# Relational layer: fp8 neighbour masks packed four to a word, row-per-partition layout for x and out, an OR-based fallback test, and the bf16 split shared between the Vector engine and GpSimd

A Trainium2 kernel in raw Bass, reviewed for correctness before it was run.

## The reference

~~~python
import numpy as np
import jax
import jax.numpy as jnp
def _softmax(x, axis=-1):
    return jax.nn.softmax(x, axis=axis)
def _gelu(x):
    return jax.nn.gelu(x, approximate=True)
def _silu(x):
    return jax.nn.silu(x)
def _sigmoid(x):
    return jax.nn.sigmoid(x)
def _layernorm(x, axis=-1, eps=1e-05):
    m = jnp.mean(x, axis=axis, keepdims=True)
    v = jnp.var(x, axis=axis, keepdims=True)
    return (x - m) / jnp.sqrt(v + eps)
def _scatter_add(tgt, idx, src, axis=0):
    return tgt.at[idx].add(src)
def _segment_sum(src, seg, n):
    return jax.ops.segment_sum(src, seg, n)
kernel_name = 'mk_adj_resnorm_d1_adj_r2_f619af'
def setup_inputs(seed: int=0):
    np.random.seed(seed)
    _w = jnp.asarray
    def _rec_inputs():
        import jax
        import jax.numpy as jnp
        _gk = jax.random.key(seed)
        x = -0.0002928 + 1 * jax.random.normal(jax.random.fold_in(_gk, 1), (8, 1024, 128), jnp.float32)
        _w = (1.0 + jnp.arange(1024, dtype=jnp.float32)) ** (-0.5)
        _w = _w / _w.mean()
        _pij = jnp.clip(0.015625 * _w[:, None] * _w[None, :], 0.0, 1.0)
        _a = jax.random.uniform(jax.random.fold_in(_gk, 2), (8, 1024, 1024)) < _pij
        adj = _a.astype(jnp.int32)
        return (x, adj)
    x, adj = _rec_inputs()
    def _L0_gnn_setup():
        import jax, jax.numpy as jnp
        import numpy as np
        B, N, D_IN, D_OUT, R = (8, 1024, 128, 128, 4)
        key = jax.random.key(seed)
        k1, k2, k3, k4 = jax.random.split(key, 4)
        x = jax.random.normal(k1, (B, N, D_IN), dtype=jnp.float32)
        adj = jnp.zeros((1,), dtype=jnp.float32)
        relation = jax.random.randint(k2, (B, N, N), 0, R + 1, dtype=jnp.int32)
        weight = jax.random.normal(k3, (R, D_IN, D_OUT), dtype=jnp.float32) * 0.05
        bias = jax.random.normal(k4, (D_OUT,), dtype=jnp.float32) * 0.05
        return {'x': x, 'adj': adj, 'relation': relation, 'weight': weight, 'bias': bias}
    _L0_gnn_all = _L0_gnn_setup()
    _L0_gnn_in = {k: v for k, v in _L0_gnn_all.items() if k in ('adj', 'weight', 'bias')}
    del _L0_gnn_all
    return {'x': x, 'adj': adj, 'L0_gnn_adj': _L0_gnn_in['adj'], 'L0_gnn_weight': _L0_gnn_in['weight'], 'L0_gnn_bias': _L0_gnn_in['bias']}
def reference(x, adj, L0_gnn_adj, L0_gnn_weight, L0_gnn_bias):
    import jax
    import jax.numpy as jnp
    def _L0_gnn_ref(x, adj, relation, weight, bias):
        import jax, jax.numpy as jnp
        import numpy as np
        B, N, D_IN, D_OUT, R = (8, 1024, 128, 128, 4)
        rel_ids = jnp.arange(1, weight.shape[0] + 1, dtype=relation.dtype)
        masks = (relation[None] == rel_ids[:, None, None, None]).astype(x.dtype)
        h = jnp.einsum('rbnm,bmd->rbnd', masks, x)
        y = jnp.einsum('rbnd,rdo->bno', h, weight)
        return y + bias
    x = _layernorm(x + _L0_gnn_ref(x, L0_gnn_adj, adj, L0_gnn_weight, L0_gnn_bias), axis=-1)
    return x
_drawn_inputs = setup_inputs
def setup_inputs(seed=0):
    import zlib
    import numpy as np
    out = dict(_drawn_inputs(seed))
    spreads = {}
    factors = {}
    for name, (base, spread) in spreads.items():
        noise = np.random.default_rng([zlib.crc32(name.encode()), seed]).standard_normal(out[name].shape)
        drawn = base * np.exp(spread * noise) if base else spread * noise
        out[name] = jnp.asarray(drawn.astype(out[name].dtype))
    for name, factor in factors.items():
        out[name] = (out[name] * factor).astype(out[name].dtype)
    return out
~~~

## The kernel before

This version passed the check below.

~~~python
import concourse.bass as bass
from concourse import mybir
from contextlib import ExitStack
Q = 4
LANES = 32
WORD = 2
HALVES = 2
PARTS = 3
SHARP = 20.0
def relational_layer(nc, x, adj, weight, bias, out):
    fp32, bf16, fp16 = mybir.dt.float32, mybir.dt.bfloat16, mybir.dt.float16
    i32, u32 = mybir.dt.int32, mybir.dt.uint32
    ALU, ACT, AX = mybir.AluOpType, mybir.ActivationFunctionType, mybir.AxisListType
    B, N, D = x.shape
    R = weight.shape[0]
    P = Q * LANES
    MQ = N // Q
    J = MQ // (WORD * LANES)
    TILES = J * WORD
    ROWS = N // HALVES
    G = ROWS // LANES
    PIECES = 2
    GP = G // PIECES
    NADJ = 4
    EPS = 1e-5
    CHUNKS = HALVES * B
    x_q = x.rearrange("b (q j k e) d -> b q k j (e d)", q=Q, j=J, k=LANES, e=WORD)
    out_q = out.rearrange("b (q j k e) d -> b q k j (e d)", q=Q, j=J, k=LANES, e=WORD)
    adj_q = adj.rearrange("b (h t k e) (q m) -> b h q e k t m", h=HALVES, k=LANES, e=WORD, q=Q)
    ctx = ExitStack()
    with ctx:
        def sb(name, shape, dt):
            return ctx.enter_context(nc.sbuf_tensor(name, shape, dt))
        def pb(name, shape, dt):
            return ctx.enter_context(nc.psum_tensor(name, shape, dt))
        def sem(name):
            return ctx.enter_context(nc.semaphore(name))
        adj_sb = sb("adj_sb", [P, NADJ, G, MQ], i32)
        mask = sb("mask", [P, 2, G, MQ], fp16)
        maskT = sb("maskT", [P, 2, G, J, LANES, WORD], fp16)
        x_sb = sb("x_sb", [P, 2, J, WORD * D], fp32)
        x_rest = sb("x_rest", [P, TILES * D], fp32)
        x_part = sb("x_part", [P, 2, PARTS, TILES, D], bf16)
        x_bias = sb("x_bias", [P, 2, TILES, D], fp32)
        h_sb = sb("h_sb", [P, 2, TILES, P], fp32)
        h_all = sb("h_all", [P, R, TILES, P], fp32)
        w_sb = sb("w_sb", [P, R, D], fp32)
        bias_sb = sb("bias_sb", [P, D], fp32)
        s_sb = sb("s_sb", [P, 2, TILES, D], fp32)
        stats = sb("stats", [P, 2, TILES, 6], fp32)
        small = sb("small", [P, 8, TILES], fp32)
        power = sb("power", [P, TILES], fp32)
        quarter = sb("quarter", [P, TILES], fp32)
        scale = sb("scale", [P, 2, TILES], fp32)
        shift = sb("shift", [P, 2, TILES], fp32)
        out_sb = sb("out_sb", [P, 2, TILES, D], fp32)
        sums = sb("sums", [P, 2, HALVES * PIECES], fp32)
        most = sb("most", [P, HALVES * PIECES], fp32)
        most_1 = sb("most_1", [P, 1], fp32)
        above = sb("above", [P, 1], fp32)
        scratch = sb("scratch", [P, 1], fp32)
        ones = sb("ones", [P, 1], fp32)
        flag = sb("flag", [1, 1], i32)
        minus_sharp = sb("minus_sharp", [P, 1], fp32)
        h_ps = pb("h_ps", [P, 2 * HALVES, ROWS], fp32)
        y_ps = pb("y_ps", [P, 2, TILES, D], fp32)
        const_loaded = sem("const_loaded")
        const_set = sem("const_set")
        x_loaded = [sem(f"x_loaded{s}") for s in range(2)]
        adj_loaded = [sem(f"adj_loaded{s}") for s in range(NADJ)]
        masked = sem("masked")
        tallied = sem("tallied")
        transposed = sem("transposed")
        x_split = sem("x_split")
        split_step = sem("split_step")
        biased = sem("biased")
        multiplied = sem("multiplied")
        h_copied = sem("h_copied")
        projected = sem("projected")
        added = sem("added")
        statistics = sem("statistics")
        scaled = sem("scaled")
        scale_step = sem("scale_step")
        normed = sem("normed")
        stored = [sem(f"stored{s}") for s in range(2)]
        flag_step = sem("flag_step")
        flag_counted = sem("flag_counted")
        flag_ready = sem("flag_ready")
        g_loaded = sem("g_loaded")
        g_split = sem("g_split")
        g_split_step = sem("g_split_step")
        g_masked = sem("g_masked")
        g_transposed = sem("g_transposed")
        g_multiplied = sem("g_multiplied")
        g_h_copied = sem("g_h_copied")
        g_projected = sem("g_projected")
        g_added = sem("g_added")
        g_statistics = sem("g_statistics")
        g_scaled = sem("g_scaled")
        g_scale_step = sem("g_scale_step")
        g_normed = sem("g_normed")
        g_stored = sem("g_stored")
        def load_adj(eng, b, hf, slot, quadrants, done):
            for q in quadrants:
                for e in range(WORD):
                    eng.dma_start(adj_sb[q * LANES:(q + 1) * LANES, slot].rearrange("p (t e) m -> p e t m", e=WORD)[:, e],
                                  adj_q[b, hf, q, e]).then_inc(done, 16)
        def load_x(eng, b, slot, done):
            for q in range(Q):
                eng.dma_start(x_sb[q * LANES:(q + 1) * LANES, slot], x_q[b, q]).then_inc(done, 16)
        def store(eng, b, slot, done):
            for q in range(Q):
                eng.dma_start(out_q[b, q], out_sb[q * LANES:(q + 1) * LANES, slot]
                              .rearrange("p (j e) d -> p j (e d)", j=J)).then_inc(done, 16)
        def split_x(pool, slot, step, step_base, split_done, bias_done):
            xs = x_sb[:, slot].rearrange("p j (e d) -> p (j e d)", e=WORD)
            xt = x_sb[:, slot].rearrange("p j (e d) -> p (j e) d", e=WORD)
            part = [x_part[:, slot, n].rearrange("p t d -> p (t d)") for n in range(PARTS)]
            nc.gpsimd.tensor_tensor(scratch[:, :], ones[:, :], ones[:, :], ALU.mult)
            nc.gpsimd.tensor_copy(part[0], xs).then_inc(step, 1)
            pool.wait_ge(step, step_base + 1)
            nc.gpsimd.tensor_tensor(x_rest[:, :], xs, part[0], ALU.subtract).then_inc(step, 1)
            pool.wait_ge(step, step_base + 2)
            nc.gpsimd.tensor_tensor(scratch[:, :], ones[:, :], ones[:, :], ALU.mult)
            nc.gpsimd.tensor_copy(part[1], x_rest[:, :]).then_inc(step, 1)
            pool.wait_ge(step, step_base + 3)
            nc.gpsimd.tensor_tensor(part[2], x_rest[:, :], part[1], ALU.subtract).then_inc(split_done, 1)
            nc.gpsimd.tensor_tensor(x_bias[:, slot], xt, bias_sb[:, :].unsqueeze(1).to_broadcast([P, TILES, D]),
                                    ALU.add).then_inc(bias_done, 1)
        def row_scales(pool, slot, step, base, done):
            st = stats[:, slot]
            even, odd, m2_even, m2_odd = st[:, :, 1], st[:, :, 4], st[:, :, 2], st[:, :, 5]
            a = [small[:, n] for n in range(8)]
            nc.gpsimd.tensor_tensor(a[0], even, odd, ALU.add)
            nc.gpsimd.tensor_tensor(a[1], even, odd, ALU.subtract)
            nc.gpsimd.tensor_tensor(a[2], m2_even, m2_odd, ALU.add).then_inc(step, 1)
            pool.wait_ge(step, base + 1)
            nc.gpsimd.tensor_tensor(a[3], a[1], a[1], ALU.mult)
            nc.gpsimd.tensor_scalar(a[4], a[2], 1.0 / D, EPS, ALU.mult, ALU.add).then_inc(step, 1)
            pool.wait_ge(step, base + 2)
            nc.gpsimd.tensor_tensor(a[5], a[3], quarter[:, :], ALU.mult).then_inc(step, 1)
            pool.wait_ge(step, base + 3)
            nc.gpsimd.tensor_tensor(a[6], a[4], a[5], ALU.add).then_inc(step, 1)
            pool.wait_ge(step, base + 4)
            nc.gpsimd.tensor_tensor(scale[:, slot], a[6], power[:, :], ALU.pow)
            nc.gpsimd.tensor_scalar(a[7], a[0], -0.5, 0.0, ALU.mult, ALU.add).then_inc(step, 1)
            pool.wait_ge(step, base + 5)
            nc.gpsimd.tensor_tensor(shift[:, slot], a[7], scale[:, slot], ALU.mult).then_inc(done, 1)
        def add_and_measure(dve, slot, add_done, add_count, stat_done):
            nc.vector.tensor_tensor(s_sb[:, slot], y_ps[:, slot], x_bias[:, slot], ALU.add).then_inc(add_done, 1)
            dve.wait_ge(add_done, add_count)
            for t in range(TILES):
                last = nc.vector.bn_stats(stats[:, slot, t, :], s_sb[:, slot, t, :])
            last.then_inc(stat_done, 1)
        def normalize(slot, done):
            for t in range(TILES):
                last = nc.vector.tensor_scalar(out_sb[:, slot, t, :], s_sb[:, slot, t, :], scale[:, slot, t:t + 1],
                                               shift[:, slot, t:t + 1], ALU.mult, ALU.add)
            last.then_inc(done, 1)
        def transpose_blocks(src, dst):
            return nc.vector.transpose(dst.rearrange("p g j i e -> p (g j i e)").bitcast(u32),
                                       src.rearrange("p g m -> p (g m)").bitcast(u32))
        def neighbour_products(hf, bank, slot):
            for j in range(J):
                for e in range(WORD):
                    for part in range(PARTS):
                        step = (j * WORD + e) * PARTS + part
                        last = nc.tensor.matmul(h_ps[:, bank], x_part[:, slot, part, j * WORD + e, :],
                                                maskT[:, hf, :, j, :, e],
                                                start=(step == 0), stop=(step == TILES * PARTS - 1))
            return last
        def by_tile(h, hf):
            quarters = slice(hf * Q // HALVES * LANES, (hf + 1) * Q // HALVES * LANES)
            return h[:, :, quarters].rearrange("p t (q k) -> p q t k", k=LANES)
        def by_half(h):
            return h.rearrange("p (q t k) -> p q t k", q=Q // HALVES, k=LANES)
        def project(h_of, slot, relations):
            for j in range(J):
                for e in range(WORD):
                    for r in range(relations):
                        last = nc.tensor.matmul(y_ps[:, slot, j * WORD + e, :], h_of(r)[:, j * WORD + e], w_sb[:, r, :],
                                                start=(r == 0), stop=(r == relations - 1))
            return last
        def over_batches(eng, step):
            def pair(u):
                for slot in range(2):
                    step(u, slot)
            pair(0)
            with eng.Fori(1, B // 2 - 1) as u:
                pair(u)
            pair(B // 2 - 1)
        def reached(n, least):
            return n >= least if type(n) is int else True
        def within(n, end):
            return n < end if type(n) is int else True
        def load_ahead(eng, u, slot, hf, quadrants):
            b = 2 * u + slot
            c = HALVES * b + hf
            if not within(c + 3, CHUNKS):
                return
            if reached(c, 1):
                eng.wait_ge(masked, PIECES * c)
            load_adj(eng, b + 1 + hf, 1 - hf, (HALVES * slot + hf + 3) % NADJ, quadrants,
                     adj_loaded[(HALVES * slot + hf + 3) % NADJ])
        block = ctx.enter_context(nc.Block())
        @block.sync
        def _(sp):
            load_x(sp, 0, 0, x_loaded[0])
            for c in range(3):
                load_adj(sp, c // HALVES, c % HALVES, c, (0, 1), adj_loaded[c])
                if c == 0:
                    sp.dma_start(w_sb[:, :, :], weight.rearrange("r d o -> d r o")).then_inc(const_loaded, 16)
                    sp.dma_start(bias_sb[:, :], bias.unsqueeze(0).to_broadcast([P, D])).then_inc(const_loaded, 16)
                    load_x(sp, 1, 1, x_loaded[1])
            def step(u, slot):
                b = 2 * u + slot
                for hf in range(HALVES):
                    load_ahead(sp, u, slot, hf, (0, 1))
                if within(b + 2, B):
                    sp.wait_ge(x_split, b + 1)
                    sp.wait_ge(biased, b + 1)
                    load_x(sp, b + 2, slot, x_loaded[slot])
                if reached(b, 2):
                    sp.wait_ge(normed, b - 1)
                    store(sp, b - 2, slot, stored[slot])
            over_batches(sp, step)
            for b in (B - 2, B - 1):
                sp.wait_ge(normed, b + 1)
                store(sp, b, b % 2, stored[b % 2])
            for slot in range(2):
                sp.wait_ge(stored[slot], 16 * Q * B // 2)
            sp.wait_ge(flag_ready, 1)
            again = sp.value_load(flag[0:1, 0:1], min_val=0, max_val=P)
            with sp.If(again > 0):
                sp.sem_inc(g_stored, 16 * Q)
                with sp.Fori(0, B) as b:
                    sp.wait_ge(g_stored, 16 * Q * (b + 1))
                    load_x(sp, b, 0, g_loaded)
                    for hf in range(HALVES):
                        load_adj(sp, b, hf, hf, range(Q), g_loaded)
                    sp.wait_ge(g_normed, b + 1)
                    store(sp, b, 0, g_stored)
                sp.wait_ge(g_stored, 16 * Q * (B + 1))
            sp.end_ifs()
        @block.gpsimd
        def _(pool):
            nc.gpsimd.memset(power[:, :], -0.5)
            nc.gpsimd.memset(quarter[:, :], 0.25)
            nc.gpsimd.memset(ones[:, :], 1.0)
            nc.gpsimd.memset(minus_sharp[:, :], -SHARP).then_inc(const_set, 1)
            pool.wait_ge(const_set, 1)
            pool.wait_ge(const_loaded, 32)
            def split(u, slot):
                b = 2 * u + slot
                pool.wait_ge(x_loaded[slot], 16 * Q * (u + 1))
                if reached(b, 2):
                    pool.wait_ge(multiplied, HALVES * (b - 1))
                    pool.wait_ge(added, b - 1)
                split_x(pool, slot, split_step, 3 * b, x_split, biased)
            def scales(b, slot):
                pool.wait_ge(statistics, b + 1)
                if reached(b, 2):
                    pool.wait_ge(normed, b - 1)
                row_scales(pool, slot, scale_step, 5 * b, scaled)
            def step(u, slot):
                b = 2 * u + slot
                if within(b + 1, B):
                    split(u + slot, 1 - slot)
                if reached(b, 1):
                    scales(b - 1, 1 - slot)
            split(0, 0)
            over_batches(pool, step)
            scales(B - 1, 1)
            pool.wait_ge(flag_ready, 1)
            again = pool.value_load(flag[0:1, 0:1], min_val=0, max_val=P)
            with pool.If(again > 0):
                with pool.Fori(0, B) as b:
                    pool.wait_ge(g_loaded, 16 * Q * (1 + WORD * HALVES) * (b + 1))
                    split_x(pool, 0, g_split_step, 3 * b, g_split, g_split)
                    pool.wait_ge(g_statistics, b + 1)
                    row_scales(pool, 0, g_scale_step, 5 * b, g_scaled)
            pool.end_ifs()
        @block.scalar
        def _(act):
            for c in range(3):
                load_adj(act, c // HALVES, c % HALVES, c, (2, 3), adj_loaded[c])
            act.wait_ge(const_set, 1)
            def copy_h(b, slot, hf):
                act.wait_ge(multiplied, HALVES * b + hf + 1)
                if reached(b, 2):
                    act.wait_ge(projected, b - 1)
                nc.scalar.copy(by_tile(h_sb[:, slot], hf), by_half(h_ps[:, HALVES * slot + hf])).then_inc(h_copied, 1)
            def step(u, slot):
                b = 2 * u + slot
                for hf in range(HALVES):
                    c = HALVES * b + hf
                    load_ahead(act, u, slot, hf, (2, 3))
                    s = HALVES * slot + hf
                    act.wait_ge(adj_loaded[s], 16 * Q * WORD * (u + 1))
                    if reached(c, 2):
                        act.wait_ge(transposed, PIECES * (c - 1))
                    if reached(b, 2):
                        act.wait_ge(tallied, b - 1)
                    for pc in range(PIECES):
                        g = slice(pc * GP, (pc + 1) * GP)
                        nc.scalar.activation(mask[:, hf, g].rearrange("p g m -> p (g m)"),
                                             adj_sb[:, s, g].rearrange("p g m -> p (g m)"), ACT.Exp,
                                             scale=SHARP, bias=minus_sharp[:, 0:1],
                                             accum_out=sums[:, slot, hf * PIECES + pc:hf * PIECES + pc + 1]
                                             ).then_inc(masked, 1)
                    if hf == 1:
                        copy_h(b, slot, 0)
                    elif reached(b, 1):
                        copy_h(b - 1, 1 - slot, 1)
            over_batches(act, step)
            copy_h(B - 1, 1, 1)
            act.wait_ge(flag_ready, 1)
            again = act.value_load(flag[0:1, 0:1], min_val=0, max_val=P)
            with act.If(again > 0):
                with act.Fori(0, B) as b:
                    with act.Fori(0, R) as r:
                        for hf in range(HALVES):
                            act.wait_ge(g_multiplied, HALVES * R * b + HALVES * r + hf + 1)
                            nc.scalar.copy(by_tile(h_all[:, r], hf), by_half(h_ps[:, hf])).then_inc(g_h_copied, 1)
            act.end_ifs()
        @block.vector
        def _(dve):
            nc.vector.memset(most[:, :], 0.0).then_inc(flag_step, 1)
            dve.wait_ge(flag_step, 1)
            def measure(b, slot):
                dve.wait_ge(projected, b + 1)
                dve.wait_ge(biased, b + 1)
                if reached(b, 2):
                    dve.wait_ge(normed, b - 1)
                    dve.wait_ge(scaled, b - 1)
                add_and_measure(dve, slot, added, b + 1, statistics)
            def finish(b, slot, u):
                dve.wait_ge(scaled, b + 1)
                if reached(u, 1):
                    dve.wait_ge(stored[slot], 16 * Q * u)
                normalize(slot, normed)
            def step(u, slot):
                b = 2 * u + slot
                for hf in range(HALVES):
                    c = HALVES * b + hf
                    if reached(c, 2):
                        dve.wait_ge(multiplied, c - 1)
                    for pc in range(PIECES):
                        dve.wait_ge(masked, PIECES * c + pc + 1)
                        g = slice(pc * GP, (pc + 1) * GP)
                        transpose_blocks(mask[:, hf, g], maskT[:, hf, g]).then_inc(transposed, 1)
                    if hf == 0 and reached(b, 2):
                        finish(b - 2, slot, u - 1)
                if reached(b, 1):
                    measure(b - 1, 1 - slot)
                    dve.wait_ge(tallied, b)
                nc.vector.tensor_tensor(most[:, :], most[:, :], sums[:, slot], ALU.max).then_inc(tallied, 1)
            over_batches(dve, step)
            dve.wait_ge(tallied, B)
            nc.vector.reduce_max(most_1[:, :], most[:, :], AX.X).then_inc(flag_step, 1)
            dve.wait_ge(flag_step, 2)
            nc.vector.tensor_scalar(above[:, :], most_1[:, :], GP * MQ + 0.5, None, ALU.is_gt).then_inc(flag_step, 1)
            finish(B - 2, 0, B // 2 - 1)
            measure(B - 1, 1)
            dve.wait_ge(flag_counted, 1)
            nc.vector.tensor_copy(flag[:, :], h_ps[0:1, 0, 0:1]).then_inc(flag_ready, 1)
            finish(B - 1, 1, B // 2 - 1)
            dve.wait_ge(flag_ready, 1)
            again = dve.value_load(flag[0:1, 0:1], min_val=0, max_val=P)
            with dve.If(again > 0):
                with dve.Fori(0, B) as b:
                    dve.wait_ge(g_loaded, 16 * Q * (1 + WORD * HALVES) * (b + 1))
                    for r in range(R):
                        for hf in range(HALVES):
                            k = HALVES * r + hf
                            if k >= 2:
                                dve.wait_ge(g_transposed, HALVES * R * b + k - 1)
                            nc.vector.tensor_scalar(mask[:, hf].rearrange("p g m -> p (g m)"),
                                                    adj_sb[:, hf].rearrange("p g m -> p (g m)"),
                                                    float(r + 1), None, ALU.is_equal).then_inc(g_masked, 1)
                            dve.wait_ge(g_masked, HALVES * R * b + k + 1)
                            if k >= 2:
                                dve.wait_ge(g_multiplied, HALVES * R * b + k - 1)
                            transpose_blocks(mask[:, hf], maskT[:, hf]).then_inc(g_transposed, 1)
                    dve.wait_ge(g_projected, b + 1)
                    dve.wait_ge(g_split, 2 * (b + 1))
                    add_and_measure(dve, 0, g_added, b + 1, g_statistics)
                    dve.wait_ge(g_scaled, b + 1)
                    normalize(0, g_normed)
            dve.end_ifs()
        @block.tensor
        def _(pe):
            def step(u, slot):
                b = 2 * u + slot
                for hf in range(HALVES):
                    c = HALVES * b + hf
                    pe.wait_ge(x_split, b + 1)
                    pe.wait_ge(transposed, PIECES * (c + 1))
                    if reached(c, 4):
                        pe.wait_ge(h_copied, c - 3)
                    neighbour_products(hf, HALVES * slot + hf, slot).then_inc(multiplied, 1)
                    if hf == 0 and reached(b, 1):
                        finish(b - 1, 1 - slot)
            def finish(b, slot):
                pe.wait_ge(h_copied, HALVES * (b + 1))
                if reached(b, 2):
                    pe.wait_ge(added, b - 1)
                project(lambda r: h_sb[:, slot], slot, 1).then_inc(projected, 1)
            pe.wait_ge(const_loaded, 32)
            over_batches(pe, step)
            finish(B - 1, 1)
            pe.wait_ge(flag_step, 3)
            pe.wait_ge(h_copied, CHUNKS)
            nc.tensor.matmul(h_ps[0:1, 0, 0:1], above[:, 0:1], ones[:, 0:1], start=True, stop=True).then_inc(flag_counted, 1)
            pe.wait_ge(flag_ready, 1)
            again = pe.value_load(flag[0:1, 0:1], min_val=0, max_val=P)
            with pe.If(again > 0):
                with pe.Fori(0, B) as b:
                    with pe.Fori(0, R) as r:
                        for hf in range(HALVES):
                            pe.wait_ge(g_split, 2 * (b + 1))
                            pe.wait_ge(g_transposed, HALVES * R * b + HALVES * r + hf + 1)
                            neighbour_products(hf, hf, 0).then_inc(g_multiplied, 1)
                            pe.wait_ge(g_h_copied, HALVES * R * b + HALVES * r + hf + 1)
                            pe.wait_ge(flag_ready, 1)
                    project(lambda r: h_all[:, r], 0, R).then_inc(g_projected, 1)
            pe.end_ifs()
_INS = ['x', 'adj', 'L0_gnn_weight', 'L0_gnn_bias']
def kernel(**inputs):
    import numpy as _np
    import concourse.bacc as _bacc
    from concourse import mybir as _mybir
    from concourse.bass_utils import run_bass_kernel_spmd as _run
    nc = _bacc.Bacc("TRN2", target_bir_lowering=False, num_devices=1)
    arrays, args = {}, []
    for name in _INS:
        a = _np.ascontiguousarray(inputs[name])
        arrays[f"in_{name}_dram"] = a
        args.append(nc.dram_tensor(f"in_{name}_dram", a.shape, _mybir.dt.from_np(a.dtype), kind="ExternalInput").ap())
    x = inputs['x']
    out = nc.dram_tensor("out_0_dram", x.shape, _mybir.dt.from_np(_np.dtype(x.dtype)), kind="ExternalOutput").ap()
    relational_layer(nc, *args, out)
    r = _run(nc, [arrays], core_ids=[0])
    return r.results[0]["out_0_dram"]
~~~

## The change

The mask becomes fp8, so one 32-bit block transpose carries four neighbours. Rows are laid out as `8p + t`, so x and out each move in one contiguous DMA per batch and each adjacency quadrant also moves in one DMA. ScalarE makes the mask with a plain Copy. VectorE ORs all mask words into `seen`, and any bit outside the pattern of 0 and 1.0 selects the general path. The two bf16 roundings of x move to VectorE, while GpSimd keeps the subtractions and the bias add.

~~~diff
--- before.py
+++ after.py
@@ -2,14 +2,15 @@
 from concourse import mybir
 from contextlib import ExitStack
 Q = 4
 LANES = 32
-WORD = 2
+WORD = 4
 HALVES = 2
 PARTS = 3
-SHARP = 20.0
+ONE_BITS = 0x38
+OTHER_BITS = 0xFFFFFFFF ^ (ONE_BITS * 0x01010101)
 def relational_layer(nc, x, adj, weight, bias, out):
-    fp32, bf16, fp16 = mybir.dt.float32, mybir.dt.bfloat16, mybir.dt.float16
+    fp32, bf16, fp8 = mybir.dt.float32, mybir.dt.bfloat16, mybir.dt.float8e4
     i32, u32 = mybir.dt.int32, mybir.dt.uint32
     ALU, ACT, AX = mybir.AluOpType, mybir.ActivationFunctionType, mybir.AxisListType
     B, N, D = x.shape
     R = weight.shape[0]
@@ -23,11 +24,11 @@
     GP = G // PIECES
     NADJ = 4
     EPS = 1e-5
     CHUNKS = HALVES * B
-    x_q = x.rearrange("b (q j k e) d -> b q k j (e d)", q=Q, j=J, k=LANES, e=WORD)
-    out_q = out.rearrange("b (q j k e) d -> b q k j (e d)", q=Q, j=J, k=LANES, e=WORD)
-    adj_q = adj.rearrange("b (h t k e) (q m) -> b h q e k t m", h=HALVES, k=LANES, e=WORD, q=Q)
+    x_p = x.rearrange("b (p t) d -> b p (t d)", p=P)
+    out_p = out.rearrange("b (p t) d -> b p (t d)", p=P)
+    adj_q = adj.rearrange("b (h g i) (q m) -> b h q i g m", h=HALVES, i=LANES, q=Q)
     ctx = ExitStack()
     with ctx:
         def sb(name, shape, dt):
             return ctx.enter_context(nc.sbuf_tensor(name, shape, dt))
@@ -35,11 +36,11 @@
             return ctx.enter_context(nc.psum_tensor(name, shape, dt))
         def sem(name):
             return ctx.enter_context(nc.semaphore(name))
         adj_sb = sb("adj_sb", [P, NADJ, G, MQ], i32)
-        mask = sb("mask", [P, 2, G, MQ], fp16)
-        maskT = sb("maskT", [P, 2, G, J, LANES, WORD], fp16)
-        x_sb = sb("x_sb", [P, 2, J, WORD * D], fp32)
+        mask = sb("mask", [P, 2, G, MQ], fp8)
+        maskT = sb("maskT", [P, 2, G, J, LANES, WORD], fp8)
+        x_sb = sb("x_sb", [P, 2, TILES, D], fp32)
         x_rest = sb("x_rest", [P, TILES * D], fp32)
         x_part = sb("x_part", [P, 2, PARTS, TILES, D], bf16)
         x_bias = sb("x_bias", [P, 2, TILES, D], fp32)
         h_sb = sb("h_sb", [P, 2, TILES, P], fp32)
@@ -53,27 +54,26 @@
         quarter = sb("quarter", [P, TILES], fp32)
         scale = sb("scale", [P, 2, TILES], fp32)
         shift = sb("shift", [P, 2, TILES], fp32)
         out_sb = sb("out_sb", [P, 2, TILES, D], fp32)
-        sums = sb("sums", [P, 2, HALVES * PIECES], fp32)
-        most = sb("most", [P, HALVES * PIECES], fp32)
-        most_1 = sb("most_1", [P, 1], fp32)
+        seen = sb("seen", [P, GP * MQ // WORD], u32)
+        seen_1 = sb("seen_1", [P, 2], u32)
         above = sb("above", [P, 1], fp32)
-        scratch = sb("scratch", [P, 1], fp32)
         ones = sb("ones", [P, 1], fp32)
         flag = sb("flag", [1, 1], i32)
-        minus_sharp = sb("minus_sharp", [P, 1], fp32)
         h_ps = pb("h_ps", [P, 2 * HALVES, ROWS], fp32)
         y_ps = pb("y_ps", [P, 2, TILES, D], fp32)
         const_loaded = sem("const_loaded")
         const_set = sem("const_set")
         x_loaded = [sem(f"x_loaded{s}") for s in range(2)]
         adj_loaded = [sem(f"adj_loaded{s}") for s in range(NADJ)]
         masked = sem("masked")
-        tallied = sem("tallied")
+        collected = sem("collected")
+        coarse = sem("coarse")
+        rest_made = sem("rest_made")
+        middle = sem("middle")
         transposed = sem("transposed")
         x_split = sem("x_split")
-        split_step = sem("split_step")
         biased = sem("biased")
         multiplied = sem("multiplied")
         h_copied = sem("h_copied")
         projected = sem("projected")
@@ -87,9 +87,11 @@
         flag_counted = sem("flag_counted")
         flag_ready = sem("flag_ready")
         g_loaded = sem("g_loaded")
         g_split = sem("g_split")
-        g_split_step = sem("g_split_step")
+        g_coarse = sem("g_coarse")
+        g_rest_made = sem("g_rest_made")
+        g_middle = sem("g_middle")
         g_masked = sem("g_masked")
         g_transposed = sem("g_transposed")
         g_multiplied = sem("g_multiplied")
         g_h_copied = sem("g_h_copied")
@@ -101,33 +103,28 @@
         g_normed = sem("g_normed")
         g_stored = sem("g_stored")
         def load_adj(eng, b, hf, slot, quadrants, done):
             for q in quadrants:
-                for e in range(WORD):
-                    eng.dma_start(adj_sb[q * LANES:(q + 1) * LANES, slot].rearrange("p (t e) m -> p e t m", e=WORD)[:, e],
-                                  adj_q[b, hf, q, e]).then_inc(done, 16)
+                eng.dma_start(adj_sb[q * LANES:(q + 1) * LANES, slot], adj_q[b, hf, q]).then_inc(done, 16)
         def load_x(eng, b, slot, done):
-            for q in range(Q):
-                eng.dma_start(x_sb[q * LANES:(q + 1) * LANES, slot], x_q[b, q]).then_inc(done, 16)
+            eng.dma_start(flat(x_sb[:, slot]), x_p[b]).then_inc(done, 16)
         def store(eng, b, slot, done):
-            for q in range(Q):
-                eng.dma_start(out_q[b, q], out_sb[q * LANES:(q + 1) * LANES, slot]
-                              .rearrange("p (j e) d -> p j (e d)", j=J)).then_inc(done, 16)
-        def split_x(pool, slot, step, step_base, split_done, bias_done):
-            xs = x_sb[:, slot].rearrange("p j (e d) -> p (j e d)", e=WORD)
-            xt = x_sb[:, slot].rearrange("p j (e d) -> p (j e) d", e=WORD)
-            part = [x_part[:, slot, n].rearrange("p t d -> p (t d)") for n in range(PARTS)]
-            nc.gpsimd.tensor_tensor(scratch[:, :], ones[:, :], ones[:, :], ALU.mult)
-            nc.gpsimd.tensor_copy(part[0], xs).then_inc(step, 1)
-            pool.wait_ge(step, step_base + 1)
-            nc.gpsimd.tensor_tensor(x_rest[:, :], xs, part[0], ALU.subtract).then_inc(step, 1)
-            pool.wait_ge(step, step_base + 2)
-            nc.gpsimd.tensor_tensor(scratch[:, :], ones[:, :], ones[:, :], ALU.mult)
-            nc.gpsimd.tensor_copy(part[1], x_rest[:, :]).then_inc(step, 1)
-            pool.wait_ge(step, step_base + 3)
-            nc.gpsimd.tensor_tensor(part[2], x_rest[:, :], part[1], ALU.subtract).then_inc(split_done, 1)
-            nc.gpsimd.tensor_tensor(x_bias[:, slot], xt, bias_sb[:, :].unsqueeze(1).to_broadcast([P, TILES, D]),
-                                    ALU.add).then_inc(bias_done, 1)
+            eng.dma_start(out_p[b], flat(out_sb[:, slot])).then_inc(done, 16)
+        def flat(tiles):
+            return tiles.rearrange("p t d -> p (t d)")
+        def round_coarse(slot, done):
+            nc.vector.tensor_copy(flat(x_part[:, slot, 0]), flat(x_sb[:, slot])).then_inc(done, 1)
+        def take_rest(slot, done):
+            nc.gpsimd.tensor_tensor(x_rest[:, :], flat(x_sb[:, slot]), flat(x_part[:, slot, 0]),
+                                    ALU.subtract).then_inc(done, 1)
+        def round_middle(slot, done):
+            nc.vector.tensor_copy(flat(x_part[:, slot, 1]), x_rest[:, :]).then_inc(done, 1)
+        def take_fine(slot, done):
+            nc.gpsimd.tensor_tensor(flat(x_part[:, slot, 2]), x_rest[:, :], flat(x_part[:, slot, 1]),
+                                    ALU.subtract).then_inc(done, 1)
+        def add_bias(slot, done):
+            nc.gpsimd.tensor_tensor(x_bias[:, slot], x_sb[:, slot],
+                                    bias_sb[:, :].unsqueeze(1).to_broadcast([P, TILES, D]), ALU.add).then_inc(done, 1)
         def row_scales(pool, slot, step, base, done):
             st = stats[:, slot]
             even, odd, m2_even, m2_odd = st[:, :, 1], st[:, :, 4], st[:, :, 2], st[:, :, 5]
             a = [small[:, n] for n in range(8)]
@@ -156,31 +153,30 @@
             for t in range(TILES):
                 last = nc.vector.tensor_scalar(out_sb[:, slot, t, :], s_sb[:, slot, t, :], scale[:, slot, t:t + 1],
                                                shift[:, slot, t:t + 1], ALU.mult, ALU.add)
             last.then_inc(done, 1)
+        def words(values):
+            return values.rearrange("p g m -> p (g m)").bitcast(u32)
         def transpose_blocks(src, dst):
-            return nc.vector.transpose(dst.rearrange("p g j i e -> p (g j i e)").bitcast(u32),
-                                       src.rearrange("p g m -> p (g m)").bitcast(u32))
+            blocks = words(src).rearrange("p (g k j) -> p g j k", k=LANES, j=J)
+            return nc.vector.transpose(dst.rearrange("p g j i e -> p (g j i e)").bitcast(u32), blocks)
         def neighbour_products(hf, bank, slot):
-            for j in range(J):
-                for e in range(WORD):
-                    for part in range(PARTS):
-                        step = (j * WORD + e) * PARTS + part
-                        last = nc.tensor.matmul(h_ps[:, bank], x_part[:, slot, part, j * WORD + e, :],
-                                                maskT[:, hf, :, j, :, e],
-                                                start=(step == 0), stop=(step == TILES * PARTS - 1))
+            for t in range(TILES):
+                for part in range(PARTS):
+                    step = t * PARTS + part
+                    last = nc.tensor.matmul(h_ps[:, bank], x_part[:, slot, part, t, :],
+                                            maskT[:, hf, :, t // WORD, :, t % WORD],
+                                            start=(step == 0), stop=(step == TILES * PARTS - 1))
             return last
-        def by_tile(h, hf):
-            quarters = slice(hf * Q // HALVES * LANES, (hf + 1) * Q // HALVES * LANES)
-            return h[:, :, quarters].rearrange("p t (q k) -> p q t k", k=LANES)
-        def by_half(h):
-            return h.rearrange("p (q t k) -> p q t k", q=Q // HALVES, k=LANES)
+        def copy_chunk(h, hf, bank):
+            half = slice(hf * P // HALVES, (hf + 1) * P // HALVES)
+            return nc.scalar.copy(h[:, :, half].rearrange("d t p -> d p t"),
+                                  h_ps[:, bank].rearrange("d (p t) -> d p t", t=TILES))
         def project(h_of, slot, relations):
-            for j in range(J):
-                for e in range(WORD):
-                    for r in range(relations):
-                        last = nc.tensor.matmul(y_ps[:, slot, j * WORD + e, :], h_of(r)[:, j * WORD + e], w_sb[:, r, :],
-                                                start=(r == 0), stop=(r == relations - 1))
+            for t in range(TILES):
+                for r in range(relations):
+                    last = nc.tensor.matmul(y_ps[:, slot, t, :], h_of(r)[:, t], w_sb[:, r, :],
+                                            start=(r == 0), stop=(r == relations - 1))
             return last
         def over_batches(eng, step):
             def pair(u):
                 for slot in range(2):
@@ -216,9 +212,9 @@
                 b = 2 * u + slot
                 for hf in range(HALVES):
                     load_ahead(sp, u, slot, hf, (0, 1))
                 if within(b + 2, B):
-                    sp.wait_ge(x_split, b + 1)
+                    sp.wait_ge(rest_made, b + 1)
                     sp.wait_ge(biased, b + 1)
                     load_x(sp, b + 2, slot, x_loaded[slot])
                 if reached(b, 2):
                     sp.wait_ge(normed, b - 1)
@@ -227,37 +223,38 @@
             for b in (B - 2, B - 1):
                 sp.wait_ge(normed, b + 1)
                 store(sp, b, b % 2, stored[b % 2])
             for slot in range(2):
-                sp.wait_ge(stored[slot], 16 * Q * B // 2)
+                sp.wait_ge(stored[slot], 16 * B // 2)
             sp.wait_ge(flag_ready, 1)
             again = sp.value_load(flag[0:1, 0:1], min_val=0, max_val=P)
             with sp.If(again > 0):
-                sp.sem_inc(g_stored, 16 * Q)
+                sp.sem_inc(g_stored, 16)
                 with sp.Fori(0, B) as b:
-                    sp.wait_ge(g_stored, 16 * Q * (b + 1))
+                    sp.wait_ge(g_stored, 16 * (b + 1))
                     load_x(sp, b, 0, g_loaded)
                     for hf in range(HALVES):
                         load_adj(sp, b, hf, hf, range(Q), g_loaded)
                     sp.wait_ge(g_normed, b + 1)
                     store(sp, b, 0, g_stored)
-                sp.wait_ge(g_stored, 16 * Q * (B + 1))
+                sp.wait_ge(g_stored, 16 * (B + 1))
             sp.end_ifs()
         @block.gpsimd
         def _(pool):
             nc.gpsimd.memset(power[:, :], -0.5)
             nc.gpsimd.memset(quarter[:, :], 0.25)
-            nc.gpsimd.memset(ones[:, :], 1.0)
-            nc.gpsimd.memset(minus_sharp[:, :], -SHARP).then_inc(const_set, 1)
+            nc.gpsimd.memset(ones[:, :], 1.0).then_inc(const_set, 1)
             pool.wait_ge(const_set, 1)
             pool.wait_ge(const_loaded, 32)
             def split(u, slot):
                 b = 2 * u + slot
-                pool.wait_ge(x_loaded[slot], 16 * Q * (u + 1))
-                if reached(b, 2):
-                    pool.wait_ge(multiplied, HALVES * (b - 1))
+                pool.wait_ge(coarse, b + 1)
+                take_rest(slot, rest_made)
+                if reached(b, 2):
                     pool.wait_ge(added, b - 1)
-                split_x(pool, slot, split_step, 3 * b, x_split, biased)
+                add_bias(slot, biased)
+                pool.wait_ge(middle, b + 1)
+                take_fine(slot, x_split)
             def scales(b, slot):
                 pool.wait_ge(statistics, b + 1)
                 if reached(b, 2):
                     pool.wait_ge(normed, b - 1)
@@ -274,41 +271,41 @@
             pool.wait_ge(flag_ready, 1)
             again = pool.value_load(flag[0:1, 0:1], min_val=0, max_val=P)
             with pool.If(again > 0):
                 with pool.Fori(0, B) as b:
-                    pool.wait_ge(g_loaded, 16 * Q * (1 + WORD * HALVES) * (b + 1))
-                    split_x(pool, 0, g_split_step, 3 * b, g_split, g_split)
+                    pool.wait_ge(g_loaded, 16 * (1 + Q * HALVES) * (b + 1))
+                    pool.wait_ge(g_coarse, b + 1)
+                    take_rest(0, g_rest_made)
+                    add_bias(0, g_split)
+                    pool.wait_ge(g_middle, b + 1)
+                    take_fine(0, g_split)
                     pool.wait_ge(g_statistics, b + 1)
                     row_scales(pool, 0, g_scale_step, 5 * b, g_scaled)
             pool.end_ifs()
         @block.scalar
         def _(act):
             for c in range(3):
                 load_adj(act, c // HALVES, c % HALVES, c, (2, 3), adj_loaded[c])
-            act.wait_ge(const_set, 1)
             def copy_h(b, slot, hf):
                 act.wait_ge(multiplied, HALVES * b + hf + 1)
                 if reached(b, 2):
                     act.wait_ge(projected, b - 1)
-                nc.scalar.copy(by_tile(h_sb[:, slot], hf), by_half(h_ps[:, HALVES * slot + hf])).then_inc(h_copied, 1)
+                copy_chunk(h_sb[:, slot], hf, HALVES * slot + hf).then_inc(h_copied, 1)
             def step(u, slot):
                 b = 2 * u + slot
                 for hf in range(HALVES):
                     c = HALVES * b + hf
-                    load_ahead(act, u, slot, hf, (2, 3))
                     s = HALVES * slot + hf
-                    act.wait_ge(adj_loaded[s], 16 * Q * WORD * (u + 1))
+                    act.wait_ge(adj_loaded[s], 16 * Q * (u + 1))
                     if reached(c, 2):
                         act.wait_ge(transposed, PIECES * (c - 1))
-                    if reached(b, 2):
-                        act.wait_ge(tallied, b - 1)
+                        act.wait_ge(collected, PIECES * (c - 1))
+                    load_ahead(act, u, slot, hf, (2, 3))
                     for pc in range(PIECES):
                         g = slice(pc * GP, (pc + 1) * GP)
                         nc.scalar.activation(mask[:, hf, g].rearrange("p g m -> p (g m)"),
-                                             adj_sb[:, s, g].rearrange("p g m -> p (g m)"), ACT.Exp,
-                                             scale=SHARP, bias=minus_sharp[:, 0:1],
-                                             accum_out=sums[:, slot, hf * PIECES + pc:hf * PIECES + pc + 1]
-                                             ).then_inc(masked, 1)
+                                             adj_sb[:, s, g].rearrange("p g m -> p (g m)"), ACT.Copy,
+                                             saturate=False).then_inc(masked, 1)
                     if hf == 1:
                         copy_h(b, slot, 0)
                     elif reached(b, 1):
                         copy_h(b - 1, 1 - slot, 1)
@@ -320,14 +317,22 @@
                 with act.Fori(0, B) as b:
                     with act.Fori(0, R) as r:
                         for hf in range(HALVES):
                             act.wait_ge(g_multiplied, HALVES * R * b + HALVES * r + hf + 1)
-                            nc.scalar.copy(by_tile(h_all[:, r], hf), by_half(h_ps[:, hf])).then_inc(g_h_copied, 1)
+                            copy_chunk(h_all[:, r], hf, hf).then_inc(g_h_copied, 1)
             act.end_ifs()
         @block.vector
         def _(dve):
-            nc.vector.memset(most[:, :], 0.0).then_inc(flag_step, 1)
-            dve.wait_ge(flag_step, 1)
+            nc.vector.memset(seen[:, :], 0).then_inc(collected, 1)
+            def coarse_part(u, slot):
+                b = 2 * u + slot
+                dve.wait_ge(x_loaded[slot], 16 * (u + 1))
+                if reached(b, 2):
+                    dve.wait_ge(multiplied, HALVES * (b - 1))
+                round_coarse(slot, coarse)
+            def middle_part(b, slot):
+                dve.wait_ge(rest_made, b + 1)
+                round_middle(slot, middle)
             def measure(b, slot):
                 dve.wait_ge(projected, b + 1)
                 dve.wait_ge(biased, b + 1)
                 if reached(b, 2):
@@ -336,9 +341,9 @@
                 add_and_measure(dve, slot, added, b + 1, statistics)
             def finish(b, slot, u):
                 dve.wait_ge(scaled, b + 1)
                 if reached(u, 1):
-                    dve.wait_ge(stored[slot], 16 * Q * u)
+                    dve.wait_ge(stored[slot], 16 * u)
                 normalize(slot, normed)
             def step(u, slot):
                 b = 2 * u + slot
                 for hf in range(HALVES):
@@ -348,19 +353,28 @@
                     for pc in range(PIECES):
                         dve.wait_ge(masked, PIECES * c + pc + 1)
                         g = slice(pc * GP, (pc + 1) * GP)
                         transpose_blocks(mask[:, hf, g], maskT[:, hf, g]).then_inc(transposed, 1)
+                        dve.wait_ge(collected, PIECES * c + pc + 1)
+                        nc.vector.tensor_tensor(seen[:, :], seen[:, :], words(mask[:, hf, g]),
+                                                ALU.bitwise_or).then_inc(collected, 1)
+                    if hf == 0 and within(b + 1, B):
+                        coarse_part(u + slot, 1 - slot)
                     if hf == 0 and reached(b, 2):
                         finish(b - 2, slot, u - 1)
                 if reached(b, 1):
                     measure(b - 1, 1 - slot)
-                    dve.wait_ge(tallied, b)
-                nc.vector.tensor_tensor(most[:, :], most[:, :], sums[:, slot], ALU.max).then_inc(tallied, 1)
+                if within(b + 1, B):
+                    middle_part(b + 1, 1 - slot)
+            coarse_part(0, 0)
+            middle_part(0, 0)
             over_batches(dve, step)
-            dve.wait_ge(tallied, B)
-            nc.vector.reduce_max(most_1[:, :], most[:, :], AX.X).then_inc(flag_step, 1)
+            dve.wait_ge(collected, PIECES * CHUNKS + 1)
+            nc.vector.tensor_reduce(seen_1[:, 0:1], seen[:, :], AX.X, ALU.bitwise_or).then_inc(flag_step, 1)
+            dve.wait_ge(flag_step, 1)
+            nc.vector.tensor_scalar(seen_1[:, 1:2], seen_1[:, 0:1], OTHER_BITS, None, ALU.bitwise_and).then_inc(flag_step, 1)
             dve.wait_ge(flag_step, 2)
-            nc.vector.tensor_scalar(above[:, :], most_1[:, :], GP * MQ + 0.5, None, ALU.is_gt).then_inc(flag_step, 1)
+            nc.vector.tensor_scalar(above[:, :], seen_1[:, 1:2], 0.0, None, ALU.not_equal).then_inc(flag_step, 1)
             finish(B - 2, 0, B // 2 - 1)
             measure(B - 1, 1)
             dve.wait_ge(flag_counted, 1)
             nc.vector.tensor_copy(flag[:, :], h_ps[0:1, 0, 0:1]).then_inc(flag_ready, 1)
@@ -368,17 +382,20 @@
             dve.wait_ge(flag_ready, 1)
             again = dve.value_load(flag[0:1, 0:1], min_val=0, max_val=P)
             with dve.If(again > 0):
                 with dve.Fori(0, B) as b:
-                    dve.wait_ge(g_loaded, 16 * Q * (1 + WORD * HALVES) * (b + 1))
+                    dve.wait_ge(g_loaded, 16 * (1 + Q * HALVES) * (b + 1))
+                    round_coarse(0, g_coarse)
+                    dve.wait_ge(g_rest_made, b + 1)
+                    round_middle(0, g_middle)
                     for r in range(R):
                         for hf in range(HALVES):
                             k = HALVES * r + hf
                             if k >= 2:
                                 dve.wait_ge(g_transposed, HALVES * R * b + k - 1)
                             nc.vector.tensor_scalar(mask[:, hf].rearrange("p g m -> p (g m)"),
                                                     adj_sb[:, hf].rearrange("p g m -> p (g m)"),
-                                                    float(r + 1), None, ALU.is_equal).then_inc(g_masked, 1)
+                                                    float(r + 1), None, ALU.is_equal, saturate=False).then_inc(g_masked, 1)
                             dve.wait_ge(g_masked, HALVES * R * b + k + 1)
                             if k >= 2:
                                 dve.wait_ge(g_multiplied, HALVES * R * b + k - 1)
                             transpose_blocks(mask[:, hf], maskT[:, hf]).then_inc(g_transposed, 1)
~~~

## The check

The check is the build for the chip, then a run in the instruction-level simulator with its race detector on. The run must end, and the outputs must be finite and agree with the reference within bounds. The ways it can end:

A. it passes
B. a data race: two accesses to the same memory (SBUF, PSUM or DRAM) that nothing orders, a PSUM bank conflict among them
C. a semaphore race: a wait that different increments can meet, or an increment or clear that is not ordered with a wait and can change what the wait sees
D. deadlock or hang: instructions wait on each other for ever, whether the build finds the cycle, the simulator stops, or the run times out
E. NaN or inf turns up in an output or on the way
F. wrong values: finite, but they differ from the reference by more than the check allows
G. a read of memory that was never written or still holds another tile's data, or an access out of bounds
H. the build refuses the kernel: no space, an operand or instruction that the hardware rules do not allow, or a check of the builder such as low-precision accumulation
I. the chip stops the program with an error

## The review, before the run

Constants: MQ=256, J=2, TILES=8, G=16, GP=8, PIECES=2, CHUNKS=16.

**Layout: safe.** Word `2k+j` of a row block holds columns `8k+4j+e`. After the block transpose, partition (q,k) holds column `8p+t` with t=4j+e. That matches `x_p`, `copy_chunk`, `project` and `out_p`.

**DMA counts: safe.**
- Each adj chunk adds 4×16, and the wait is `16 * Q * (u + 1)`.
- x and out add 16 per batch.
- `g_loaded` adds 16×9 per batch.

**x split: cross-engine order closed.**
- `coarse` → `rest_made` → `middle` → `x_split` chains the two engines.
- `round_coarse` waits for `multiplied` of batch b-2 before it reuses `x_part`.
- `load_x` waits for `rest_made` and `biased`, which cover all three readers of `x_sb`.
- `add_bias` waits for `added`.
- `x_rest` has a single buffer. For b=1 and b=2, `take_rest` follows the previous `take_fine` on GpSimd with no wait between. This is a same-engine write after read in program order, so it is a smaller doubt. From b=3 the waits in `row_scales` lie between them.

**Deadlock: none found.** `middle_part(b+1)` needs `rest_made`, which needs only `coarse` from earlier in the same DVE step. GpSimd's `added` wait is met by `measure(b-1)`, which DVE runs before `middle_part`.

**Flag: counts safe.** `collected` ends at 1+32=33, which the final wait asks for. `flag_step` reaches 3. With adj in {0,1}, the bytes are 0x00 or 0x38, so the masked value is 0 and the general path is skipped.

**mask: least trusted.** ScalarE writes it. VectorE now reads it twice per piece, first in the transpose and then in the OR. The OR is
`nc.vector.tensor_tensor(seen[:, :], seen[:, :], words(mask[:, hf, g]), ALU.bitwise_or).then_inc(collected, 1)`.

The semaphore does not start from zero work, because `nc.vector.memset(seen[:, :], 0).then_inc(collected, 1)` takes the first count. After the OR of (chunk c, piece pc), `collected` is 2c+pc+2. VectorE's own waits include this offset (`PIECES * c + pc + 1`). ScalarE's does not: `act.wait_ge(collected, PIECES * (c - 1))`.

Chunk c reuses the half of chunk c-2, whose last OR brings the count to 2c-1. The wait asks for 2c-2, which is only the OR of piece 0. At c=2 the counts are memset 1, OR(0,0) 2 and OR(0,1) 3, and ScalarE waits for 2. Its second activation then overwrites `mask[:, 0, 8:16]`, and nothing waits for OR(0,1), which reads those bytes.

Other paths that might order the two:
- `transposed >= 2(c-1)` ends at the transpose issued just before that OR.
- `copy_h` waits for `multiplied` of chunk c-2, which depends on the same transposes and on `x_split`. The `middle` behind that `x_split` was issued before chunk c-2's last OR.
- `adj_loaded` and `projected` reach back to still older VectorE work.

So the pair is unordered at every c from 2 to 15. In time the OR probably ends first, because ScalarE also waits for 24 matmuls of chunk c-2. Values would then be right, and a detector that credits every increment already seen would stay silent. One that credits only the increments the wait requires reports it.

**Builder risks.**
- The transpose takes a 4-D strided input and a 2-D output of equal element count.
- bf16 is multiplied with fp8.
- `saturate=False` is passed to `activation` and `tensor_scalar`.
- `tensor_reduce` runs with bitwise_or and a positional axis.
- The AND immediate is 0xC7C7C7C7. The Trainium skill's page on DVE scalar operands says bit-vector immediates are raw 32-bit patterns, which supports it.

None of these looks clearly illegal.

**Numerics: safe.** Masks are exact and x is still three bf16 parts accumulated in fp32 PSUM.

A 24%, B 57%, C 2%, D 2%, E 1%, F 3%, G 1%, H 9%, I 1%.

Forecast: B.

## The result

The version failed with a data race.

~~~text
RaceCondition: Single-core race (core 0)
WRITE(x_rest) without proper synchronization with prior op READ(x_rest) which is Pool instruction #11, but this WRITE is only synchronized with Pool instructions through #9.
Prior Instruction I-285 :  PL TensorTensor wait:S[middle]>=1 out=[dt.bfloat16@x_part_set+2048:[[6144, 128], [1, 1024]]] in=[dt.float32@x_rest_set:[[1024, 128], [1, 1024]], dt.bfloat16@x_part_set+1024:[[6144, 128], [1, 1024]]] op=AluOpType.subtract  update:S[x_split]++1
Current Instruction I-287 :  PL TensorTensor wait:S[coarse]>=2 out=[dt.float32@x_rest_set:[[1024, 128], [1, 1024]]] in=[dt.float32@x_sb_set+1024:[[2048, 128], [1, 1024]], dt.bfloat16@x_part_set+3072:[[6144, 128], [1, 1024]]] op=AluOpType.subtract  update:S[rest_made]++1
~~~

## The repair

A later version passed the same check. Against the failing version:

~~~diff
--- before.py
+++ after.py
@@ -56,8 +56,8 @@
         shift = sb("shift", [P, 2, TILES], fp32)
         out_sb = sb("out_sb", [P, 2, TILES, D], fp32)
         seen = sb("seen", [P, GP * MQ // WORD], u32)
-        seen_1 = sb("seen_1", [P, 2], u32)
-        above = sb("above", [P, 1], fp32)
+        above = sb("above", [P, 2], fp32)
+        scratch = sb("scratch", [P, 1], fp32)
         ones = sb("ones", [P, 1], fp32)
         flag = sb("flag", [1, 1], i32)
         h_ps = pb("h_ps", [P, 2 * HALVES, ROWS], fp32)
@@ -160,6 +160,8 @@
             blocks = words(src).rearrange("p (g k j) -> p g j k", k=LANES, j=J)
             return nc.vector.transpose(dst.rearrange("p g j i e -> p (g j i e)").bitcast(u32), blocks)
         def neighbour_products(hf, bank, slot):
+            nc.tensor.matmul(h_ps[:, bank, 0:1], x_part[:, slot, 0, 0, :], x_part[:, slot, 0, 0, 0:1],
+                             start=True, stop=True)
             for t in range(TILES):
                 for part in range(PARTS):
                     step = t * PARTS + part
@@ -248,6 +250,8 @@
             def split(u, slot):
                 b = 2 * u + slot
                 pool.wait_ge(coarse, b + 1)
+                if reached(b, 1):
+                    pool.wait_ge(x_split, b)
                 take_rest(slot, rest_made)
                 if reached(b, 2):
                     pool.wait_ge(added, b - 1)
@@ -298,7 +302,7 @@
                     act.wait_ge(adj_loaded[s], 16 * Q * (u + 1))
                     if reached(c, 2):
                         act.wait_ge(transposed, PIECES * (c - 1))
-                        act.wait_ge(collected, PIECES * (c - 1))
+                        act.wait_ge(collected, PIECES * (c - 1) + 1)
                     load_ahead(act, u, slot, hf, (2, 3))
                     for pc in range(PIECES):
                         g = slice(pc * GP, (pc + 1) * GP)
@@ -369,11 +373,11 @@
             middle_part(0, 0)
             over_batches(dve, step)
             dve.wait_ge(collected, PIECES * CHUNKS + 1)
-            nc.vector.tensor_reduce(seen_1[:, 0:1], seen[:, :], AX.X, ALU.bitwise_or).then_inc(flag_step, 1)
+            nc.vector.tensor_scalar(seen[:, :], seen[:, :], OTHER_BITS, None, ALU.bitwise_and).then_inc(flag_step, 1)
             dve.wait_ge(flag_step, 1)
-            nc.vector.tensor_scalar(seen_1[:, 1:2], seen_1[:, 0:1], OTHER_BITS, None, ALU.bitwise_and).then_inc(flag_step, 1)
+            nc.vector.reduce_max(above[:, 0:1], seen[:, :], AX.X).then_inc(flag_step, 1)
             dve.wait_ge(flag_step, 2)
-            nc.vector.tensor_scalar(above[:, :], seen_1[:, 1:2], 0.0, None, ALU.not_equal).then_inc(flag_step, 1)
+            nc.vector.tensor_scalar(above[:, 1:2], above[:, 0:1], 0.0, None, ALU.is_gt).then_inc(flag_step, 1)
             finish(B - 2, 0, B // 2 - 1)
             measure(B - 1, 1)
             dve.wait_ge(flag_counted, 1)
@@ -392,6 +396,7 @@
                             k = HALVES * r + hf
                             if k >= 2:
                                 dve.wait_ge(g_transposed, HALVES * R * b + k - 1)
+                                nc.vector.memset(scratch[:, :], 0.0)
                             nc.vector.tensor_scalar(mask[:, hf].rearrange("p g m -> p (g m)"),
                                                     adj_sb[:, hf].rearrange("p g m -> p (g m)"),
                                                     float(r + 1), None, ALU.is_equal, saturate=False).then_inc(g_masked, 1)
@@ -428,7 +433,7 @@
             finish(B - 1, 1)
             pe.wait_ge(flag_step, 3)
             pe.wait_ge(h_copied, CHUNKS)
-            nc.tensor.matmul(h_ps[0:1, 0, 0:1], above[:, 0:1], ones[:, 0:1], start=True, stop=True).then_inc(flag_counted, 1)
+            nc.tensor.matmul(h_ps[0:1, 0, 0:1], above[:, 1:2], ones[:, 0:1], start=True, stop=True).then_inc(flag_counted, 1)
             pe.wait_ge(flag_ready, 1)
             again = pe.value_load(flag[0:1, 0:1], min_val=0, max_val=P)
             with pe.If(again > 0):
~~~

## Which parts matter

Each of these was run through the same check:

- the repair without its part at lines 163 to 163 (from `for t in range(TILES):`) of the failing version: passed the check
- the repair without its part at lines 395 to 431 (from `nc.vector.tensor_scalar(mask[:, hf].rearrange("p g m -> p (g m)"),`) of the failing version: passed the check
- only the part of the repair at lines 251 to 251 (from `take_rest(slot, rest_made)`) of the failing version: failed with a data race ("RaceCondition: Single-core race (core 0) / WRITE(mask) without proper synchronization with prior op READ(mask) which is DVE instruction #7, but this WRITE is only synchronized with DVE instructions through #6. / Prior Instruction I-811 : DVE TensorTensor wait:S[collected]>=2 out=[dt.uint32@seen_set:[[512, 128], [1, 512]]] in=[dt.uint32@seen_set:[[512, 128], [1, 512]], dt.uint32@mask_set+512:[[2048, 128], [1, 512]]] op=AluOpType.bitwise_or  update:S[collected]++1")
- only the part of the repair at lines 372 to 376 (from `nc.vector.tensor_reduce(seen_1[:, 0:1], seen[:, :], AX.X, ALU.bitwise_`) of the failing version: was refused by the build ("IndexError: slice (Some(1), Some(2), None) for dimension 1 is out of range [0, 1] for [128, 1] /   line 459, in kernel: relational_layer(nc, *args, out) /   line 323, in relational_layer: @block.vector")
- the repair without its part at lines 301 to 301 (from `act.wait_ge(collected, PIECES * (c - 1))`) of the failing version: failed with a data race ("RaceCondition: Single-core race (core 0) / WRITE(mask) without proper synchronization with prior op READ(mask) which is DVE instruction #7, but this WRITE is only synchronized with DVE instructions through #6. / Prior Instruction I-811 : DVE TensorTensor wait:S[collected]>=2 out=[dt.uint32@seen_set:[[512, 128], [1, 512]]] in=[dt.uint32@seen_set:[[512, 128], [1, 512]], dt.uint32@mask_set+512:[[2048, 128], [1, 512]]] op=AluOpType.bitwise_or  update:S[collected]++1")
- only the part of the repair at lines 163 to 163 (from `for t in range(TILES):`) of the failing version: failed with a data race, as before

## Why

**The reported race.** `x_rest` has one buffer for all batches. `take_rest` writes it and `take_fine` reads it, both on GpSimd. In `split`, the only wait before the write is `pool.wait_ge(coarse, b + 1)`.

At b=1 GpSimd runs `split(0, 0)` and then, in the first step, `split(0, 1)`. `scales` is skipped because `reached(b, 1)` is false at b=0. So `take_fine` of batch 0 is followed directly by `take_rest` of batch 1. The message shows this pair. The reader waits for `S[middle]>=1` and increments `x_split`. The writer waits for `S[coarse]>=2` and writes `x_rest`.

**What `coarse >= 2` proves.** VectorE makes that increment in `coarse_part(0, 1)`. Earlier it ran `middle_part(0, 0)`, which waits for `rest_made >= 1`. So `coarse >= 2` covers GpSimd up to `take_rest` of batch 0. After it come `add_bias` and `take_fine`, two instructions later, which fits "#11" against "through #9". Nothing behind `coarse >= 2` waits for `x_split`.

By the code, b=2 is open too. Its `coarse` waits for `multiplied >= 2`, which covers only batch 0's `x_split`. From b=3 the waits in `row_scales` lie between.

The earlier version made both roundings on GpSimd. Its `pool.wait_ge(step, step_base + 1)` waited on a later GpSimd instruction than the previous batch's last read of `x_rest`. Moving the roundings to VectorE replaced that wait with one that proves less.

**A second race.** `act.wait_ge(collected, PIECES * (c - 1))` ignores the count taken by the memset of `seen`. The last OR of chunk c-2 brings `collected` to 2c-1, and the wait asks for 2c-2.

The run with only the `x_split` wait added reports this race. DVE #7 reads `mask_set+512`, which is half 0, piece 1, with wait `S[collected]>=2`. The VectorE order is memset, coarse, middle, transpose, OR, transpose, OR, so #7 is the second OR and #6 the transpose that `transposed >= 2` covers.

**The repair.**
- `pool.wait_ge(x_split, b)` under `if reached(b, 1)` removes the reported race. `take_fine` of batch b-1 brings `x_split` to b. With this part alone, the `x_rest` report is gone and the mask race appears.
- `act.wait_ge(collected, PIECES * (c - 1) + 1)` removes the second. The repair without it fails with the mask race.
- Both are real ordering edges, not a way round the checker.
- The extra matmul in `neighbour_products` is not needed for this check: the repair passes without it, and alone it leaves the failure as before.
- The part with the `scratch` memset and the flag matmul's `above[:, 1:2]` is not needed for this check either. With adjacency values 0 and 1 the flag is 0, so the `If` bodies are not entered.

**Not settled.** The two wait changes alone were not run. The rewrite of the flag tail (`tensor_reduce` with `bitwise_or` replaced by an AND and `reduce_max`) was tried alone only without the wider `above`, which gave the IndexError. So no run shows whether the old tail would have passed. The failing version did get through the build with it. No run shown enters the general path.

## On a chip

The reported `x_rest` race probably does no harm on a chip: the Trainium skill's GPSIMD Engine Reference says each core starts the next instruction after finishing its own share of the last, and both instructions use the same partitions. The mask race is between two engines with no ordering, so a late OR could read the new chunk and miss a value in the old one, although the long work between them makes that unlikely; this rests on the code alone, and with 0/1 adjacency the output would not change.

## The review in hindsight

The letter was right and the first report was another pair. The review saw that pair: "For b=1 and b=2, `take_rest` follows the previous `take_fine` on GpSimd with no wait between." It then discounted it: "This is a same-engine write after read in program order, so it is a smaller doubt." That took program order on one engine to count as ordering.

The report shows otherwise, and the code hints at it. VectorE waits for its own `normed` in `measure` before it rewrites `s_sb`, and for its own `g_transposed` before it rewrites `mask`. Both are same-engine writes after reads. Asking what `coarse >= 2` proves about GpSimd would have ended at `take_rest` of batch 0.

The mask race it put first is real. The run with only the `x_split` wait reports exactly the OR of chunk 0, piece 1 that the count 2c-1 against 2c-2 pointed to, and the repair without that one-count correction fails on it. The step that found it was adding the memset's increment to the count.

## What to carry to other kernels

When work moves from one engine to another, list every ordering that the removed waits gave by accident, above all the reuse of single-buffered scratch in the next trip. Here the checker did not accept program order on GpSimd between a read and a later write; check which wait proves that the read has finished. When an initial memset also increments a semaphore, check that every wait on it, on every engine, counts that increment.
